# A change to a kernel

A Trainium2 kernel in raw Bass. Each change is traced through the code before it is run; then its result is given, and at the end why.

## The inputs

From the reference program:

~~~python
kernel_name = 'mk_adaln_d1_jaxref_r8_a8bb87'
~~~

The reference program's inputs, by name, type and shape:

~~~text
L0_attn_hidden_states: float32 [8, 512, 128]
L0_attn_in_proj_w: float32 [512, 128]
L0_attn_conv_w: float32 [256, 1, 4]
L0_attn_conv_b: float32 [256]
L0_attn_x_proj_w: float32 [40, 256]
L0_attn_dt_w: float32 [256, 8]
L0_attn_dt_b: float32 [256]
L0_attn_A_log: float32 [256, 16]
L0_attn_D: float32 [256]
L0_attn_out_proj_w: float32 [128, 256]
L0_ffn_router_w: float32 [128, 8]
L0_ffn_router_b: float32 [8]
L0_ffn_sw1: float32 [128, 256]
L0_ffn_sb1: float32 [256]
L0_ffn_sw2: float32 [256, 128]
L0_ffn_sb2: float32 [128]
L0_ffn_rw1: float32 [8, 128, 256]
L0_ffn_rb1: float32 [8, 256]
L0_ffn_rw2: float32 [8, 256, 128]
L0_ffn_rb2: float32 [8, 128]
L0_c: float32 [8, 128]
L0_wmod: float32 [128, 768]
~~~

## The kernel

This version passes the check below. Parts that the changes do not touch are left out, as marked.

~~~python
from contextlib import ExitStack
import concourse.bass as bass
from concourse import mybir
F32 = mybir.dt.float32
F32R = mybir.dt.float32r
ALU = mybir.AluOpType
ACT = mybir.ActivationFunctionType
AX = mybir.AxisListType
B, L, DM = 8, 512, 128
DI = 2 * DM
NS = 16
R = 8
KC = 4
E, H = 8, 256
P = 128
NT = L // P
Q = DI // P
HQ = H // P
NG = 4
NC = NS // NG
CH = NC * Q
M_UP = (E + 1) * HQ
GROUPS = 2
EG = E // GROUPS
DOWNS = GROUPS * NT
UN = 2 * CH
NU = NG // 2
EPS = 1e-5
GATE_MIN = 0.25
STATE_RING = 4
DECAY_RING = 8
AHEAD = 6
BC_RING = 2
MIX_AT = {8: (0,), 9: (1,), 10: (2,), 11: (3, 4), 12: (5,), 13: (6, 7)}
ROW_RB1, ROW_SB1, ROW_CONVB, ROW_DTB, ROW_D, ROWS = 0, 16, 18, 20, 22, 24
SA, CA, GA, SB, CB, GB = range(6)
class Batch:
    def __init__(self, index, parity):
        self.i = index
        self.p = parity
def adaln_mamba_moe_kernel(nc, x, in_proj_w, conv_w, conv_b, x_proj_w, dt_w, dt_b, a_log, d_skip,
                           out_proj_w, router_w, router_b, sw1, sb1, sw2, sb2, rw1, rb1, rw2, rb2,
                           cond, wmod, out):
    bc_dram = nc.dram_tensor("bc_rows", [B, 2 * NS, L], F32).ap()
    with ExitStack() as ctx:
        def sb(name, shape, dtype=F32):
            return ctx.enter_context(nc.sbuf_tensor(name, shape, dtype))
        def sem(name):
            return ctx.enter_context(nc.semaphore(name))
# ... lines 50 to 67 left out
        before = sb("before", [P, E, E], mybir.dt.bfloat16)
# ... lines 69 to 74 left out
        delta = sb("delta", [P, 2, Q, L])
        decay = sb("decay", [P, DECAY_RING, NU, L])
        state = sb("state", [P, STATE_RING, NU, L])
        bc = sb("bc", [P, BC_RING, 2, NG, L])
        gT_mix = sb("gT_mix", [P, NT * DI])
        g_soft = sb("g_soft", [P, Q, L])
        x1 = sb("x1", [P, NT, DM])
        h2 = sb("h2", [P, L])
        h2_hi = sb("h2_hi", [P, L], F32R)
        h2_lo = sb("h2_lo", [P, L], F32R)
        h1 = sb("h1", [P, M_UP, L])
        w9 = sb("w9", [P, NT, E + 1])
        out_sb = sb("out_sb", [P, NT, DM])
        table_scratch = sb("table_scratch", [P, 4])
        bn = sb("bn", [P, NT, 6])
        mean_var = sb("mean_var", [P, 2, NT, 2])
        rstd = sb("rstd", [P, 2, NT])
        router_stats = sb("router_stats", [P, 2 * NT + 1])
        rmax, rsum = router_stats[:, 0:NT], router_stats[:, NT:2 * NT]
        pace = router_stats[:, 2 * NT:2 * NT + 1]
        gT = gT_mix[:, :].rearrange("p (t c) -> p t c", t=NT)
        mix = gT_mix[:, :].rearrange("p (g e d) -> p g e d", g=2, e=EG)
        gt_eq = gT_mix[:, 0:2 * NT * E * E].rearrange("p (g t e j) -> p g t e j", g=2, t=NT, e=E)
        lg, ex, pr, rank = (gT_mix[:, k * NT * E:(k + 1) * NT * E].rearrange("p (t e) -> p t e", t=NT)
                            for k in range(2 * E, 2 * E + 4))
        xhat2 = out_sb
        turned = h2
        bcdt = rows[0:2 * NS + R, :]
        w9T = rows[64:64 + E + 1, :]
        dt_wT = small_w[0:2 * NS + R, :].rearrange("p (q d) -> p q d", q=Q)
        down_bias = small_w[64:64 + E + 1, 0:DM]
        raw = h1[:, :, :].rearrange("p m t -> p (m t)")
        in_raw = raw[:, 0:4 * DM].rearrange("p (j d) -> p j d", j=4)
        conv_raw = raw[:, 512:512 + Q * KC].rearrange("p (q k) -> p q k", q=Q)
        conv_in_raw = raw[:, 1024:2048].rearrange("p (q k d) -> p q k d", q=Q, k=KC)
        xp_raw = raw[0:2 * NS + R, 2048:2048 + DI]
        dt_raw = raw[:, 2560:2560 + Q * (2 * NS + R)].rearrange("p (q r) -> p q r", q=Q)
        out_raw = raw[:, 3072:3072 + DI]
        vec_raw = raw[0:ROWS, 3584:3584 + P]
        cond_raw = raw[0:B, 3712:3712 + DM]
        condT = raw[:, 3840:3840 + B]
        a_raw = raw[:, 3904:3904 + Q * NS].rearrange("p (q n) -> p q n", q=Q)
        wmod_sb = raw[:, 5120:5120 + 6 * DM]
        up_raw = raw[:, 5888:5888 + (E + 1) * H].rearrange("p (e h) -> p e h", e=E + 1)
        psum = ctx.enter_context(nc.psum_tensor("psum", [P, 8, 512], F32))
        Y = (psum[:, 0, :], psum[:, 1, :])
        IN = psum[:, 2:4, :]
        A = (psum[:, 4, :], psum[:, 5, :])
        OUTP = psum[:, 6, :]
        G_ROWS = psum[:, 6:8, :].rearrange("p a c -> p (a c)")
        MISC = psum[:, 7, :]
        MOD = psum[:, 6, 0:6 * B]
        cond_in = sem("condition_in")
        vec_in = sem("vectors_in")
        taps_in = sem("convolution_in")
        proj_in = sem("projections_in")
        experts_in = sem("experts_in")
        x_in = sem("x_in")
        x1_in = sem("residual_in")
        bc_stored = sem("bc_stored")
        b_in = [sem(f"b_in{i}") for i in range(BC_RING)]
        c_in = [sem(f"c_in{i}") for i in range(BC_RING)]
        out_stored = sem("out_stored")
        const_made = sem("const_made")
        raw_ready = sem("conv_scaled")
        set_mm = sem("setup_matmul")
        set_ev = sem("setup_evacuated")
        cond_silu = sem("cond_silu")
        gate_steps = sem("gate_steps")
        a_exp = sem("a_exp")
        bn_done = sem("bn_done")
        stats_done = sem("stats_done")
        rstd_eps = sem("rstd_eps")
        rstd_done = sem("rstd_done")
        xhat_done = sem("xhat_done")
        xT_done = sem("xT_done")
        h_done = sem("h_done")
        conv_done = sem("conv_done")
        xb_done = sem("xb_done")
        z_done = sem("z_done")
        zs_done = sem("zs_done")
        xproj_done = sem("xproj_done")
        bcdt_done = sem("bcdt_done")
        dt_done = sem("dt_done")
        sp_abs = sem("softplus_abs")
        sp_relu = sem("softplus_relu")
        delta_step = sem("delta_steps")
        sp_exp = sem("softplus_exp")
        sp_ln = sem("softplus_ln")
        delta_done = sem("delta_done")
        skip_done = sem("skip_done")
        du_done = sem("du_done")
        decay_done = sem("decay_done")
        input_done = sem("input_done")
        scan_done = sem("scan_done")
        read_done = sem("readout_done")
        yacc_done = sem("yacc_done")
        skip_acc = sem("skip_accumulated")
        gT_done = sem("gT_done")
        g_tr = sem("g_transposed")
        g_done = sem("g_done")
        oproj_done = sem("oproj_done")
        att_done = sem("attention_rows_done")
        attT_done = sem("attention_transposed")
        x1_done = sem("x1_done")
        bn2_done = sem("bn2_done")
        stats2_done = sem("stats2_done")
        rstd2_eps = sem("rstd2_eps")
        rstd2_done = sem("rstd2_done")
        xhat2_done = sem("xhat2_done")
        x1T_done = sem("x1T_done")
        h2_done = sem("h2_done")
        h2_high = sem("h2_high")
        h2_split = sem("h2_split")
        up_high = sem("up_high")
        up_split = sem("up_split")
        router_mm = sem("router_matmul")
        lg_step = sem("router_logits_steps")
        router_exp = sem("router_exp")
        prob_step = sem("router_prob_steps")
        w9_done = sem("weights_done")
        w9T_mm = sem("weights_transposed")
        w9T_done = sem("weightsT_done")
        up_done = sem("up_done")
        gelu_done = sem("gelu_done")
        down_done = sem("down_done")
        shared_done = sem("shared_done")
        mixmul_done = sem("mixmul_done")
        mixT_done = sem("mix_accumulated")
        acc_done = sem("expert_rows_done")
        accT_done = sem("experts_transposed")
        out_done = sem("out_done")
        silu_table = sem("silu_table_loaded")
        exp_table = sem("exp_table_loaded")
        gelu_table = sem("gelu_table_loaded")
        block = ctx.enter_context(nc.Block())
        def units_after(b, u):
            return b.i * UN + (u + 1)
        def unit(u):
            return u // (2 * Q), (u // 2) % Q, NU * (u % 2)
        CONSTS = 8
        EXPERT_LOADS = 8 * 16
        MM_COND, MM_MOD, MM_TAPS, MM_PROJ, MM_VEC = range(1, 6)
        EV_MOD, EV_TAPS, EV_PROJ, EV_VEC = range(1, 5)
        def mixed_after(a, j):
            return mixmul_done, DOWNS * a.i + j + 1
        UP_RING = (A[0], A[1], OUTP)
        def is_last(b):
            return isinstance(b.i, int) and b.i == B - 1
        def residual_tile(b):
            return x_sb[:, :, :] if is_last(b) else x1[:, :, :]
        def pipeline(eng, slots, setup=None):
            slots(None, None, None, Batch(0, 0))
            if setup:
                setup()
            slots(None, None, Batch(0, 0), Batch(1, 1))
            for i in range(B + 1):
                slots(*(Batch(k, k % 2) if 0 <= k < B else None for k in (i, i - 1, i + 1, i + 2)))
        @block.sync
        def _(sp):
            first = [
                (taps_in, in_raw, in_proj_w.rearrange("(j p) d -> p j d", p=P)),
                (taps_in, conv_raw, conv_w.rearrange("(q p) o k -> p q (o k)", p=P)),
                (proj_in, xp_raw[0:2 * NS, :], x_proj_w[R:R + 2 * NS, :]),
                (proj_in, xp_raw[2 * NS:2 * NS + R, :], x_proj_w[0:R, :]),
                (proj_in, out_raw, out_proj_w),
            ]
            experts = [
                (router_sb[:, :], router_w),
                (router_bias[:, :], router_b.partition_broadcast(P)),
                (up_raw[:, 0:E, :], rw1.rearrange("e d h -> d e h")),
                (up_raw[:, E, :], sw1),
                (down_w[:, 0:E, :, :], rw2.rearrange("e (q p) d -> p e q d", p=P)),
                (down_w[:, E, :, :], sw2.rearrange("(q p) d -> p q d", p=P)),
                (down_bias[0:E, :], rb2),
                (down_bias[E:E + 1, :], sb2.rearrange("(a d) -> a d", a=1)),
            ]
            sp.dma_start(x_sb[:, :, :], x[0].rearrange("(t p) d -> p t d", p=P)).then_inc(x_in, 16)
            for arrived, dst, src in first:
                sp.dma_start(dst, src).then_inc(arrived, 16)
            sp.wait_ge(const_made, CONSTS)
            sp.dma_start(dt_raw[:, :, 2 * NS:2 * NS + R],
                         dt_w.rearrange("(q p) r -> p q r", p=P)).then_inc(proj_in, 16)
            for dst, src in experts:
                sp.dma_start(dst, src).then_inc(experts_in, 16)
            def load_bc(b, pair):
                slot = pair % BC_RING
                for which, arrived in enumerate((b_in[slot], c_in[slot])):
                    if not (isinstance(b.i, int) and b.i * NC + pair < BC_RING):
                        sp.wait_ge(read_done if which else input_done,
                                   units_after(b, 2 * Q * (pair - BC_RING) + 2 * Q - 1))
                    src = bc_dram[b.i, which * NS + pair * NG:which * NS + (pair + 1) * NG, :]
                    sp.dma_start(bc[:, slot, which, :, :].rearrange("p n t -> p (n t)"),
                                 src.rearrange("n t -> (n t)").partition_broadcast(P)
                                 ).then_inc(arrived, 16)
            def load_x(m):
                sp.dma_start(x_sb[:, :, :], x[m.i].rearrange("(t p) d -> p t d", p=P)
                             ).then_inc(x_in, 16)
            def load_residual(b):
                sp.dma_start(residual_tile(b), x[b.i].rearrange("(t p) d -> p t d", p=P)
                             ).then_inc(x1_in, 16)
# ... lines 276 to 305 left out
        def _(pool):
# ... lines 307 to 319 left out
            def make_rstd(which, stats, eps_added, done, b):
                pool.wait_ge(stats, b.i + 1)
                pool.tensor_tensor(rstd[:, which, :], mean_var[:, which, :, 1], eps_tile,
                                   ALU.add).then_inc(eps_added, 1)
                pool.wait_ge(eps_added, b.i + 1)
                pool.tensor_tensor(rstd[:, which, :], rstd[:, which, :], minus_half,
                                   ALU.pow).then_inc(done, 1)
            def readout(b, u, paced=True):
                pair, q, first = unit(u)
                if u % (2 * Q) == 0:
                    pool.wait_ge(c_in[pair % BC_RING], b.i * 32 + 16 * (pair // BC_RING + 1))
                if paced:
                    pool.wait_ge(input_done, units_after(b, u + 1))
                pool.wait_ge(scan_done, units_after(b, u))
                pool.tensor_tensor(state[:, u % STATE_RING, :, :], state[:, u % STATE_RING, :, :],
                                   bc[:, pair % BC_RING, 1, first:first + NU, :],
                                   ALU.mult).then_inc(read_done, 1)
            def slots(b, a, n, m):
                if a:
                    readout(a, UN - 1, paced=b is not None)
                for u in range(UN - 1):
                    if b:
                        readout(b, u)
                    if a and u == 2:
                        make_rstd(1, stats2_done, rstd2_eps, rstd2_done, a)
                    if m and u == 5:
                        make_rstd(0, stats_done, rstd_eps, rstd_done, m)
            pipeline(pool, slots)
        @block.tensor
        def _(pe):
# ... lines 350 to 378 left out
            def y_start(b):
                if not (isinstance(b.i, int) and b.i == 0):
                    pe.wait_ge(gT_done, b.i)
                pe.wait_ge(skip_done, Q * b.i + Q)
                for q in range(Q):
                    for t in range(NT):
                        last = nc.tensor.matmul(Y[q][:, t * P:(t + 1) * P],
                                                skip[:, q, t * P:(t + 1) * P], ident[:, :],
                                                start=(t == 0), stop=False, is_transpose=True,
                                                skip_group_check=True)
                last.then_inc(skip_acc, 1)
            def y_add(b, u):
                _, q, _ = unit(u)
                pe.wait_ge(read_done, units_after(b, u))
                for s in range(NU):
                    for t in range(NT):
                        last = nc.tensor.matmul(Y[q][:, t * P:(t + 1) * P],
                                                state[:, u % STATE_RING, s, t * P:(t + 1) * P],
                                                ident[:, :], start=False,
                                                stop=(u in (UN - 3, UN - 1) and s == NU - 1),
                                                is_transpose=True, skip_group_check=True)
                last.then_inc(yacc_done, 1)
            def x_transpose(m, n, a):
                pe.wait_ge(xhat_done, m.i + 1)
                if a:
                    pe.wait_ge(w9T_done, a.i + 1)
                elif n:
                    pe.wait_ge(bcdt_done, n.i + 1)
                for t in range(NT):
                    last = nc.tensor.transpose(MISC[:, t * P:(t + 1) * P], x_sb[:, t, :], ident[:, :])
                last.then_inc(xT_done, 1)
# ... lines 410 to 422 left out
            def z_proj(n, half):
                pe.wait_ge(sp_abs, Q * n.i + half + 1)
                for t in range(2):
                    rows_of = KC - 1 + (2 * half + t) * P
                    last = nc.tensor.matmul(A[half][:, t * DI:(t + 1) * DI],
                                            h_sb[:, rows_of:rows_of + P],
                                            z_wT[:, :], start=True, stop=True)
                last.then_inc(z_done, 1)
            def x_proj(n):
                if isinstance(n.i, int) and n.i == 0:
                    pe.wait_ge(set_ev, EV_PROJ)
                pe.wait_ge(xb_done, Q * n.i + Q)
                for q in range(Q):
                    last = nc.tensor.matmul(MISC[0:2 * NS + R, :], xp_wT[:, q, :], du[:, n.p, q, :],
                                            start=(q == 0), stop=(q == Q - 1))
                last.then_inc(xproj_done, 1)
            def dt_proj(n, q):
                pe.wait_ge(bcdt_done, n.i + 1)
                nc.tensor.matmul(A[q], dt_wT[2 * NS:2 * NS + R, q, :],
                                 bcdt[2 * NS:2 * NS + R, :], start=True,
                                 stop=True).then_inc(dt_done, 1)
# ... lines 444 to 456 left out
            def out_proj(a):
                pe.wait_ge(g_done, a.i + 1)
                for q in range(Q):
                    last = nc.tensor.matmul(OUTP, out_wT[:, q, :], g_soft[:, q, :],
                                            start=(q == 0), stop=(q == Q - 1))
                last.then_inc(oproj_done, 1)
            def att_transpose(a):
                pe.wait_ge(att_done, a.i + 1)
                for t in range(NT):
                    last = nc.tensor.transpose(OUTP[:, t * DM:(t + 1) * DM],
                                               turned[:, t * P:(t + 1) * P], ident[:, :])
                last.then_inc(attT_done, 1)
            def keep_busy(a, n, count):
                if n:
                    pe.wait_ge(zs_done, 2 * n.i + 2)
                else:
                    pe.wait_ge(mixmul_done, DOWNS * a.i)
                for k in range(count):
                    nc.tensor.transpose(A[1][:, 0:P], ident[:, :], ident[:, :])
            def x1_transpose(a):
                pe.wait_ge(xhat2_done, a.i + 1)
                for t in range(NT):
                    last = nc.tensor.transpose(MISC[:, t * P:(t + 1) * P], xhat2[:, t, :], ident[:, :])
                last.then_inc(x1T_done, 1)
            def router(a):
                if isinstance(a.i, int) and a.i == 0:
                    pe.wait_ge(experts_in, EXPERT_LOADS)
                pe.wait_ge(h2_high, a.i + 1)
                for t in range(NT):
                    last = nc.tensor.matmul(MISC[:, t * E:(t + 1) * E], h2[:, t * P:(t + 1) * P],
                                            router_sb[:, :], start=True, stop=True)
                last.then_inc(router_mm, 1)
# ... lines 489 to 508 left out
            def weights_transpose(a):
                pe.wait_ge(w9_done, a.i + 1)
                pe.wait_ge(lg_step, 3 * a.i + 1)
                for t in range(NT):
                    last = nc.tensor.transpose(MISC[0:E + 1, t * P:(t + 1) * P], w9[:, t, :],
                                               ident[:, :])
                last.then_inc(w9T_mm, 1)
            def shared_down(a):
                pe.wait_ge(gelu_done, M_UP * a.i + M_UP)
                pe.wait_ge(w9T_done, a.i + 1)
                for q in range(HQ):
                    nc.tensor.matmul(OUTP, down_w[:, E, q, :], h1[:, E * HQ + q, :],
                                     start=(q == 0), stop=False, skip_group_check=True)
                nc.tensor.matmul(OUTP, down_bias[:, :], w9T[:, :], start=False, stop=False,
                                 skip_group_check=True).then_inc(shared_done, 1)
# ... lines 524 to 537 left out
            def mix_add(a, j):
                t = j % NT
                pe.wait_ge(*mixed_after(a, j))
                for e in range(EG):
                    last = nc.tensor.matmul(OUTP[:, t * P:(t + 1) * P], mix[:, j % 2, e, :],
                                            ident[:, :], start=False,
                                            stop=(j == DOWNS - 1 and e == EG - 1),
                                            is_transpose=True, skip_group_check=True)
                last.then_inc(mixT_done, 1)
            def acc_transpose(a):
                pe.wait_ge(acc_done, a.i + 1)
                for t in range(NT):
                    last = nc.tensor.transpose(OUTP[:, t * DM:(t + 1) * DM],
                                               turned[:, t * P:(t + 1) * P], ident[:, :])
                last.then_inc(accT_done, 1)
            def slots(b, a, n, m):
                if n:
                    conv_in(n, 0)
                if a:
                    y_add(a, UN - 3)
                if n:
                    conv_in(n, 1)
                if a:
                    y_add(a, UN - 2)
                    y_add(a, UN - 1)
                if n:
                    x_proj(n)
# ... lines 565 to 569 left out
                    out_proj(a)
                if n:
                    dt_proj(n, 0)
                if a:
                    att_transpose(a)
                if n:
                    dt_proj(n, 1)
                if b:
                    y_add(b, 0)
                if n:
                    z_proj(n, 0)
                    z_proj(n, 1)
                if b:
                    y_add(b, 1)
                if a:
                    keep_busy(a, n, 14)
                    x1_transpose(a)
                    keep_busy(a, n, 12)
                    router(a)
                for k in range(M_UP):
                    if a:
                        up(a, n, k)
                    if b and k in (2, 8, 14):
                        y_add(b, 2 + (k - 2) // 6)
                if a:
                    weights_transpose(a)
                    shared_down(a)
                    down(a, 0)
                if b:
                    y_add(b, 5)
                if a:
                    down(a, 1)
                if b:
                    y_add(b, 6)
                for u in range(8, UN - 2):
                    for j in MIX_AT[u]:
                        if a and j + 2 < DOWNS:
                            down(a, j + 2)
                        if a:
                            mix_add(a, j)
                    if m and u == 10:
                        x_transpose(m, n, a)
                    if b:
                        y_add(b, u - 1)
                if a:
                    acc_transpose(a)
            pipeline(pe, slots, setup)
        @block.scalar
        def _(act):
            loads = [
                (cond_in, cond_raw, cond),
                (cond_in, wmod_sb, wmod),
                (vec_in, vec_raw[ROW_RB1:ROW_SB1, :], rb1.rearrange("e (q p) -> (e q) p", p=P)),
                (vec_in, vec_raw[ROW_SB1:ROW_CONVB, :], sb1.rearrange("(q p) -> q p", p=P)),
                (vec_in, vec_raw[ROW_CONVB:ROW_DTB, :], conv_b.rearrange("(q p) -> q p", p=P)),
                (vec_in, vec_raw[ROW_DTB:ROW_D, :], dt_b.rearrange("(q p) -> q p", p=P)),
                (vec_in, vec_raw[ROW_D:ROWS, :], d_skip.rearrange("(q p) -> q p", p=P)),
                (vec_in, a_raw, a_log.rearrange("(q p) n -> p q n", p=P)),
            ]
            for arrived, dst, src in loads:
                act.dma_start(dst, src).then_inc(arrived, 16)
            act.wait_ge(set_mm, MM_COND)
            nc.scalar.activation(condT, psum[:, 2, 0:B], ACT.Silu).then_inc(cond_silu, 1)
            def setup():
                act.wait_ge(vec_in, 6 * 16)
                nc.scalar.activation(a_neg[:, :, :], a_raw, ACT.Exp).then_inc(a_exp, 1)
            def load_silu_table(n):
                if not (isinstance(n.i, int) and n.i == 0):
                    act.wait_ge(silu_table, n.i)
                nc.scalar.activation(table_scratch[:, 0:1], eps_tile[:, 0:1],
                                     ACT.Silu).then_inc(silu_table, 1)
            def load_gelu_table(a):
                if not (isinstance(a.i, int) and a.i == 0):
                    act.wait_ge(gelu_table, a.i)
                nc.scalar.activation(table_scratch[:, 2:3], eps_tile[:, 0:1],
                                     ACT.Gelu).then_inc(gelu_table, 1)
            def load_exp_table(a):
                if not (isinstance(a.i, int) and a.i == 0):
                    act.wait_ge(exp_table, a.i)
                nc.scalar.activation(table_scratch[:, 1:2], eps_tile[:, 0:1],
                                     ACT.Exp).then_inc(exp_table, 1)
            def decays(b, u):
                pair, q, first = unit(u)
                r = u % DECAY_RING
                if u == 0:
                    act.wait_ge(delta_done, Q * b.i + Q)
                if not (isinstance(b.i, int) and b.i == 0 and u < DECAY_RING):
                    act.wait_ge(scan_done, units_after(b, u - DECAY_RING))
                for s in range(NU):
                    k = pair * NG + first + s
                    last = nc.scalar.activation(decay[:, r, s, 1:L], delta[:, b.p, q, 1:L], ACT.Exp,
                                                scale=a_neg[:, q, k:k + 1])
                last.then_inc(decay_done, 1)
            def h_rows(n):
                act.wait_ge(xT_done, n.i + 1)
                if not (isinstance(n.i, int) and n.i == 0):
                    act.wait_ge(z_done, 2 * n.i)
                else:
                    act.wait_ge(set_ev, EV_MOD)
                nc.scalar.activation(h_sb[:, KC - 1:KC - 1 + L], MISC, ACT.Identity,
                                     scale=modT[:, 1, bass.ds(n.i, 1)],
                                     bias=modT[:, 0, bass.ds(n.i, 1)]).then_inc(h_done, 1)
            def x_silu(n, q):
                if q == 0 and not (isinstance(n.i, int) and n.i < 2):
                    act.wait_ge(input_done, (n.i - 1) * UN)
                if q == 0 and n.i == 0:
                    act.wait_ge(set_ev, EV_VEC)
                act.wait_ge(conv_done, Q * n.i + q + 1)
                nc.scalar.activation(du[:, n.p, q, :], A[q], ACT.Silu,
                                     bias=vec[:, ROW_CONVB + q:ROW_CONVB + q + 1]
                                     ).then_inc(xb_done, 1)
            def skip_term(n):
                act.wait_ge(delta_done, Q * n.i + Q)
                for q in range(Q):
                    act.wait_ge(xb_done, Q * n.i + q + 1)
                    nc.scalar.activation(skip[:, q, :], du[:, n.p, q, :], ACT.Identity,
                                         scale=vec[:, ROW_D + q:ROW_D + q + 1]).then_inc(skip_done, 1)
            def z_gate(n):
                if not (isinstance(n.i, int) and n.i < 2):
                    act.wait_ge(gT_done, n.i - 1)
                zs = z_silu[:, n.p, :, :].rearrange("p t c -> p (t c)")
                for j in range(2):
                    act.wait_ge(z_done, 2 * n.i + j + 1)
                    nc.scalar.activation(zs[:, j * 512:(j + 1) * 512], A[j],
                                         ACT.Silu).then_inc(zs_done, 1)
            def bcdt_rows(n):
                act.wait_ge(xproj_done, n.i + 1)
                if not (isinstance(n.i, int) and n.i == 0):
                    act.wait_ge(bc_stored, n.i * 16)
                    act.wait_ge(dt_done, Q * n.i)
                nc.scalar.activation(bcdt[:, :], MISC[0:2 * NS + R, :], ACT.Copy).then_inc(bcdt_done, 1)
            def softplus_relu(n, q):
                act.wait_ge(dt_done, Q * n.i + q + 1)
                nc.scalar.activation(delta[:, n.p, q, :], A[q], ACT.Relu,
                                     bias=vec[:, ROW_DTB + q:ROW_DTB + q + 1]).then_inc(sp_relu, 1)
            def softplus_abs(n, q, b):
                if b:
                    act.wait_ge(skip_acc, b.i + 1)
                act.wait_ge(dt_done, Q * n.i + q + 1)
                nc.scalar.activation(skip[:, q, :], A[q], ACT.Abs,
                                     bias=vec[:, ROW_DTB + q:ROW_DTB + q + 1]).then_inc(sp_abs, 1)
            def softplus_exp(n, a):
                act.wait_ge(sp_abs, Q * n.i + Q)
                if a:
                    act.wait_ge(oproj_done, a.i + 1)
                elif n.i > 0:
                    act.wait_ge(delta_done, Q * n.i)
                nc.scalar.activation(g_soft[:, :, :], skip[:, :, :], ACT.Exp,
                                     scale=-1.0).then_inc(sp_exp, 1)
            def softplus_log(n):
                act.wait_ge(sp_exp, n.i + 1)
                nc.scalar.activation(skip[:, :, :], g_soft[:, :, :], ACT.Ln,
                                     bias=1.0).then_inc(sp_ln, 1)
            def g_rows(a, n):
                act.wait_ge(g_tr, a.i + 1)
                act.wait_ge(delta_done, Q * a.i + 2 * Q if n or isinstance(a.i, int) and a.i < B - 1
                            else Q * B)
                nc.scalar.activation(g_soft[:, :, :].rearrange("p q t -> p (q t)"), G_ROWS,
                                     ACT.Copy).then_inc(g_done, 1)
            def att_rows(a):
                act.wait_ge(oproj_done, a.i + 1)
                nc.scalar.activation(turned[:, :], OUTP, ACT.Copy,
                                     scale=gateT[:, 0, bass.ds(a.i, 1)]).then_inc(att_done, 1)
            def mix_scaled(a, j):
                group, t = j // NT, j % NT
                if j == 0:
                    act.wait_ge(w9_done, a.i + 1)
                act.wait_ge(down_done, DOWNS * a.i + j + 1)
                if j >= 2:
                    act.wait_ge(mixT_done, DOWNS * a.i + j - 1)
                for e in range(EG):
                    last = nc.scalar.activation(mix[:, j % 2, e, :],
                                                A[j % 2][:, e * DM:(e + 1) * DM], ACT.Copy,
                                                scale=w9[:, t, group * EG + e:group * EG + e + 1])
                last.then_inc(mixmul_done, 1)
            def acc_rows(a):
                act.wait_ge(mixT_done, DOWNS * a.i + DOWNS)
                nc.scalar.activation(turned[:, :], OUTP, ACT.Copy,
                                     scale=gateT[:, 1, bass.ds(a.i, 1)]).then_inc(acc_done, 1)
            def h2_rows(a):
                act.wait_ge(x1T_done, a.i + 1)
                nc.scalar.activation(h2[:, :], MISC, ACT.Identity, scale=modT[:, 3, bass.ds(a.i, 1)],
                                     bias=modT[:, 2, bass.ds(a.i, 1)]).then_inc(h2_done, 1)
                nc.scalar.activation(h2_hi[:, :], MISC, ACT.Identity,
                                     scale=modT[:, 3, bass.ds(a.i, 1)],
                                     bias=modT[:, 2, bass.ds(a.i, 1)]).then_inc(h2_high, 1)
            def router_e(a):
                act.wait_ge(lg_step, 3 * a.i + 3)
                nc.scalar.activation(ex[:, :, :], lg[:, :, :], ACT.Exp).then_inc(router_exp, 1)
            def weights_out(a):
                act.wait_ge(w9T_mm, a.i + 1)
                if not (isinstance(a.i, int) and a.i == 0):
                    act.wait_ge(shared_done, a.i)
                nc.scalar.activation(w9T[:, :], MISC[0:E + 1, :], ACT.Copy).then_inc(w9T_done, 1)
            def gelu(a, m):
                act.wait_ge(up_done, M_UP * a.i + m + 1)
                if m == 0 and not (isinstance(a.i, int) and a.i == 0):
                    act.wait_ge(down_done, DOWNS * a.i)
                bias = ROW_RB1 + m
                nc.scalar.activation(h1[:, m, :], UP_RING[m % 3], ACT.Gelu,
                                     bias=vec[:, bias:bias + 1]).then_inc(gelu_done, 1)
            def slots(b, a, n, m):
                if n:
                    load_silu_table(n)
                    x_silu(n, 0)
                    x_silu(n, 1)
                    bcdt_rows(n)
                if a:
                    g_rows(a, n)
                    att_rows(a)
                for q in range(Q):
                    if n:
                        softplus_relu(n, q)
                        softplus_abs(n, q, b)
                if n and n.i > 0:
                    z_gate(n)
                if n:
                    softplus_exp(n, a)
                if a:
                    load_exp_table(a)
                    h2_rows(a)
                if b:
                    decays(b, AHEAD)
                    decays(b, AHEAD + 1)
                if a:
                    router_e(a)
                    load_gelu_table(a)
                    for k in range(M_UP):
                        gelu(a, k)
                    weights_out(a)
                if n:
                    softplus_log(n)
                if b:
                    decays(b, AHEAD + 2)
                for j in range(DOWNS - 1):
                    if b:
                        decays(b, AHEAD + 3 + j)
                    if n and j in (4, 5):
                        decays(n, j - 4)
                    if m and j == 6:
                        h_rows(m)
                    if a:
                        mix_scaled(a, j)
                if n:
                    decays(n, 2)
                if a:
                    mix_scaled(a, DOWNS - 1)
                    acc_rows(a)
                if n:
                    skip_term(n)
                    for u in range(3, AHEAD):
                        decays(n, u)
                    if n.i == 0:
                        z_gate(n)
            pipeline(act, slots, setup)
        @block.vector
        def _(dve):
            nc.vector.memset(h_sb[:, 0:KC - 1], 0.0)
            nc.vector.memset(decay[:, :, :, 0:1], 0.0)
            def setup():
                dve.wait_ge(taps_in, 2 * 16)
                for q in range(Q):
                    for k in range(KC):
                        last = nc.vector.tensor_scalar(conv_in_raw[:, q, k, :], in_raw[:, q, :],
                                                       conv_raw[:, q, k:k + 1], None, ALU.mult)
                last.then_inc(raw_ready, 1)
                dve.wait_ge(set_mm, MM_MOD)
                for j in range(4):
                    last = nc.vector.tensor_scalar(modT[:, j, :], MOD[:, j * B:(j + 1) * B],
                                                   float(j % 2), None, ALU.add)
                last.then_inc(set_ev, 1)
                raw_gates = MOD[:, 4 * B:6 * B].rearrange("p (g b) -> p g b", g=2)
                nc.vector.tensor_scalar(gate_sign[:, :, :], raw_gates, 0.0, 2.0, ALU.is_ge,
                                        ALU.mult).then_inc(gate_steps, 1)
                nc.vector.tensor_scalar(gateT[:, :, :], raw_gates, -1.0, GATE_MIN, ALU.mult,
                                        ALU.max).then_inc(gate_steps, 1)
                dve.wait_ge(gate_steps, 2)
                nc.vector.tensor_tensor(gateT[:, :, :], gateT[:, :, :], raw_gates,
                                        ALU.max).then_inc(gate_steps, 1)
                dve.wait_ge(gate_steps, 3)
                nc.vector.scalar_tensor_tensor(out=gateT[:, :, :], in0=gate_sign[:, :, :],
                                               scalar=-1.0, in1=gateT[:, :, :], op0=ALU.add,
                                               op1=ALU.mult).then_inc(gate_steps, 1)
                dve.wait_ge(set_mm, MM_TAPS)
                for q in range(Q):
                    last = nc.vector.tensor_copy(
                        conv_in_wT[:, q, :, :].rearrange("p k c -> p (k c)"), psum[:, 4 + q, :])
                last.then_inc(set_ev, 1)
                dve.wait_ge(set_mm, MM_PROJ)
                nc.vector.tensor_copy(z_wT[:, :], psum[:, 0, 0:DI])
                nc.vector.tensor_copy(out_wT[:, :, :].rearrange("p q d -> p (q d)"),
                                      psum[:, 0, DI:2 * DI])
                nc.vector.tensor_copy(small_w[0:2 * NS + R, :], psum[0:2 * NS + R, 1, 0:DI])
                for q in range(Q):
                    last = nc.vector.tensor_copy(xp_wT[:, q, :],
                                                 psum[:, 1, DI + q * 64:DI + q * 64 + 2 * NS + R])
                last.then_inc(set_ev, 1)
                dve.wait_ge(set_mm, MM_VEC)
                nc.vector.tensor_copy(vec[:, :], psum[:, 3, 0:ROWS]).then_inc(set_ev, 1)
                dve.wait_ge(a_exp, 1)
                nc.vector.tensor_scalar(a_neg[:, :, :], a_neg[:, :, :], -1.0, None, ALU.mult)
            def stats(n):
                dve.wait_ge(x_in, 16 * n.i + 16)
                for t in range(NT):
                    last = nc.vector.bn_stats(bn[:, t, :], x_sb[:, t, :])
                last.then_inc(bn_done, 1)
                dve.wait_ge(bn_done, n.i + 1)
                nc.vector.memset(pace, 0.0)
                for t in range(NT):
                    last = nc.vector.bn_aggr(mean_var[:, 0, t, :], bn[:, t, :])
                last.then_inc(stats_done, 1)
            def xhat(n):
                dve.wait_ge(rstd_done, n.i + 1)
                for t in range(NT):
                    last = nc.vector.tensor_scalar(x_sb[:, t, :], x_sb[:, t, :],
                                                   mean_var[:, 0, t, 0:1], rstd[:, 0, t:t + 1],
                                                   ALU.subtract, ALU.mult)
                last.then_inc(xhat_done, 1)
            def make_delta(n):
                e = g_soft[:, :, :]
                d = delta[:, n.p, :, :]
                dve.wait_ge(sp_relu, Q * n.i + Q)
                dve.wait_ge(sp_exp, n.i + 1)
                nc.vector.tensor_tensor(d, d, e, ALU.add).then_inc(delta_step, 1)
                dve.wait_ge(delta_step, 3 * n.i + 1)
                dve.wait_ge(sp_ln, n.i + 1)
                nc.vector.tensor_scalar(e, e, 1.0, 1.0, ALU.add,
                                        ALU.subtract).then_inc(delta_step, 1)
                dve.wait_ge(delta_step, 3 * n.i + 2)
                nc.vector.tensor_tensor(d, d, e, ALU.subtract).then_inc(delta_step, 1)
                dve.wait_ge(delta_step, 3 * n.i + 3)
                for q in range(Q):
                    nc.vector.tensor_tensor(delta[:, n.p, q, :], delta[:, n.p, q, :],
                                            skip[:, q, :], ALU.add).then_inc(delta_done, 1)
            def delta_x(n):
                dve.wait_ge(delta_done, Q * n.i + Q)
                dve.wait_ge(xproj_done, n.i + 1)
                dve.wait_ge(skip_done, Q * n.i + Q)
                nc.vector.tensor_tensor(du[:, n.p, :, :], du[:, n.p, :, :], delta[:, n.p, :, :],
                                        ALU.mult).then_inc(du_done, 1)
            def scan_input(b, u):
                pair, q, first = unit(u)
                if u == 0:
                    dve.wait_ge(du_done, b.i + 1)
                if u % (2 * Q) == 0:
                    dve.wait_ge(b_in[pair % BC_RING], b.i * 32 + 16 * (pair // BC_RING + 1))
                if not (isinstance(b.i, int) and b.i == 0 and u == 0):
                    dve.wait_ge(scan_done, units_after(b, u - 1))
                nc.vector.tensor_tensor(IN, bc[:, pair % BC_RING, 0, first:first + NU, :],
                                        du[:, b.p, q:q + 1, :].broadcast_to([P, NU, L]),
                                        ALU.mult).then_inc(input_done, 1)
            def scan(b, u):
                dve.wait_ge(decay_done, units_after(b, u))
                if not (isinstance(b.i, int) and b.i == 0 and u < STATE_RING):
                    dve.wait_ge(yacc_done, units_after(b, u - STATE_RING))
                dve.wait_ge(input_done, units_after(b, u))
                nc.vector.tensor_tensor_scan(
                    state[:, u % STATE_RING, :, :].rearrange("p n t -> p (n t)"),
                    decay[:, u % DECAY_RING, :, :].rearrange("p n t -> p (n t)"),
                    IN.rearrange("p n t -> p (n t)"), 0.0, ALU.mult, ALU.add).then_inc(scan_done, 1)
            def gate_y(a):
                dve.wait_ge(yacc_done, units_after(a, UN - 1))
                dve.wait_ge(zs_done, 2 * a.i + 2)
                if not (isinstance(a.i, int) and a.i == 0):
                    dve.wait_ge(mixT_done, DOWNS * a.i)
                nc.vector.tensor_tensor(
                    gT.rearrange("p t (q c) -> p q t c", q=Q),
                    psum[:, 0:2, :].rearrange("p q (t c) -> p q t c", t=NT),
                    z_silu[:, a.p, :, :].rearrange("p t (q c) -> p q t c", q=Q),
                    ALU.mult).then_inc(gT_done, 1)
            def residual(a):
                x1_tile = residual_tile(a)
                dve.wait_ge(x1_in, 16 * a.i + 16)
                dve.wait_ge(attT_done, a.i + 1)
                nc.vector.tensor_tensor(x1_tile, OUTP.rearrange("p (t d) -> p t d", t=NT), x1_tile,
                                        ALU.add).then_inc(x1_done, 1)
                dve.wait_ge(x1_done, a.i + 1)
                for t in range(NT):
                    last = nc.vector.bn_stats(bn[:, t, :], x1_tile[:, t, :])
                last.then_inc(bn2_done, 1)
                dve.wait_ge(bn2_done, a.i + 1)
                nc.vector.memset(pace, 0.0)
                for t in range(NT):
                    last = nc.vector.bn_aggr(mean_var[:, 1, t, :], bn[:, t, :])
                last.then_inc(stats2_done, 1)
            def x1hat(a):
                x1_tile = residual_tile(a)
                dve.wait_ge(rstd2_done, a.i + 1)
                if not (isinstance(a.i, int) and a.i == 0):
                    dve.wait_ge(out_stored, 16 * a.i)
                for t in range(NT):
                    last = nc.vector.tensor_scalar(xhat2[:, t, :], x1_tile[:, t, :],
                                                   mean_var[:, 1, t, 0:1], rstd[:, 1, t:t + 1],
                                                   ALU.subtract, ALU.mult)
                last.then_inc(xhat2_done, 1)
            def logits(a):
                if isinstance(a.i, int) and a.i == 0:
                    dve.wait_ge(experts_in, EXPERT_LOADS)
                dve.wait_ge(router_mm, a.i + 1)
                dve.wait_ge(g_tr, a.i + 1)
                nc.vector.tensor_tensor(lg[:, :, :], MISC[:, 0:NT * E].rearrange("p (t e) -> p t e", t=NT),
                                        router_bias[:, :].unsqueeze(1).broadcast_to([P, NT, E]),
                                        ALU.add).then_inc(lg_step, 1)
                dve.wait_ge(lg_step, 3 * a.i + 1)
                nc.vector.tensor_reduce(rmax, lg[:, :, :], AX.X, ALU.max).then_inc(lg_step, 1)
                dve.wait_ge(lg_step, 3 * a.i + 2)
                nc.vector.tensor_tensor(lg[:, :, :], lg[:, :, :],
                                        rmax.unsqueeze(2).broadcast_to([P, NT, E]),
                                        ALU.subtract).then_inc(lg_step, 1)
            def top2(a):
                k = 8 * a.i
                dve.wait_ge(router_exp, a.i + 1)
                nc.vector.tensor_reduce(rsum, ex[:, :, :], AX.X, ALU.add).then_inc(prob_step, 1)
                dve.wait_ge(prob_step, k + 1)
                nc.vector.reciprocal(rmax, rsum).then_inc(prob_step, 1)
                dve.wait_ge(prob_step, k + 2)
                nc.vector.tensor_tensor(pr[:, :, :], ex[:, :, :],
                                        rmax.unsqueeze(2).broadcast_to([P, NT, E]),
                                        ALU.mult).then_inc(prob_step, 1)
                dve.wait_ge(prob_step, k + 3)
                mine = pr[:, :, :].unsqueeze(3).broadcast_to([P, NT, E, E])
                other = pr[:, :, :].unsqueeze(2).broadcast_to([P, NT, E, E])
                nc.vector.tensor_tensor(gt_eq[:, 1, :, :, :], other, mine, ALU.is_equal
                                        ).then_inc(prob_step, 1)
                nc.vector.tensor_tensor(gt_eq[:, 0, :, :, :], other, mine, ALU.is_gt
                                        ).then_inc(prob_step, 1)
                dve.wait_ge(prob_step, k + 5)
                nc.vector.tensor_tensor(
                    gt_eq[:, 1, :, :, :], gt_eq[:, 1, :, :, :],
                    before[:, :, :].unsqueeze(1).broadcast_to([P, NT, E, E]),
                    ALU.mult).then_inc(prob_step, 1)
                dve.wait_ge(prob_step, k + 6)
                nc.vector.tensor_tensor(gt_eq[:, 0, :, :, :], gt_eq[:, 0, :, :, :],
                                        gt_eq[:, 1, :, :, :], ALU.add).then_inc(prob_step, 1)
                dve.wait_ge(prob_step, k + 7)
                nc.vector.tensor_reduce(rank[:, :, :], gt_eq[:, 0, :, :, :], AX.X,
                                        ALU.add).then_inc(prob_step, 1)
                dve.wait_ge(prob_step, k + 8)
                nc.vector.scalar_tensor_tensor(out=w9[:, :, 0:E], in0=rank[:, :, :], scalar=1.5,
                                               in1=pr[:, :, :], op0=ALU.is_lt,
                                               op1=ALU.mult).then_inc(w9_done, 1)
            def split_up_weights():
                dve.wait_ge(experts_in, EXPERT_LOADS)
                nc.vector.tensor_copy(up_hi[:, :, :], up_raw).then_inc(up_high, 1)
                dve.wait_ge(up_high, 1)
                nc.vector.tensor_tensor(up_lo[:, :, :], up_raw, up_hi[:, :, :].bitcast(F32),
                                        ALU.subtract).then_inc(up_split, 1)
            def split_h2(a):
                dve.wait_ge(h2_high, a.i + 1)
                if not (isinstance(a.i, int) and a.i == 0):
                    dve.wait_ge(up_done, M_UP * a.i)
                nc.vector.tensor_tensor(h2_lo[:, :], h2[:, :], h2_hi[:, :].bitcast(F32),
                                        ALU.subtract).then_inc(h2_split, 1)
            def finish(a):
                dve.wait_ge(accT_done, a.i + 1)
                nc.vector.tensor_tensor(out_sb[:, :, :], OUTP.rearrange("p (t d) -> p t d", t=NT),
                                        residual_tile(a), ALU.add).then_inc(out_done, 1)
            def slots(b, a, n, m):
# ... lines 1028 to 1069 left out
                if n:
                    make_delta(n)
                for u in range(8, UN):
                    if b:
                        scan_input(b, u)
                    if a:
                        if u == UN - 1:
                            finish(a)
                    if b:
# ... lines 1079 to 1082 left out
_INS = ["L0_attn_hidden_states", "L0_attn_in_proj_w", "L0_attn_conv_w", "L0_attn_conv_b",
# ... lines 1084 to 1087 left out
_OUTS = [((B, L, DM), "float32")]
def kernel(**inputs):
# ... lines 1090 to 1095 left out
    for name in _INS:
        a = _np.ascontiguousarray(inputs[name])
        arrays[f"in_{name}_dram"] = a
        args.append(nc.dram_tensor(f"in_{name}_dram", a.shape, _mybir.dt.from_np(a.dtype),
                                   kind="ExternalInput").ap())
    for i, (shape, dtype) in enumerate(_OUTS):
        dt = _mybir.dt.from_np(_np.dtype(dtype))
        args.append(nc.dram_tensor(f"out_{i}_dram", shape, dt, kind="ExternalOutput").ap())
# ... lines 1104 to 1107 left out
~~~

## The check

Each version is built for the chip and then run in the instruction-level simulator with its race detector on. The run must end, and the outputs must be finite and agree with the reference within bounds. A version can fail by a data race, a semaphore race, a deadlock, NaN or inf, wrong values, a read of memory that it has not written, or a refusal by the build. The simulator fills memory that was never written with NaN and refuses most reads of bytes that still belong to an earlier tile.

## Change 1, to the kernel above

~~~diff
--- before.py
+++ after.py
@@ -804,6 +804,8 @@
                 for j in range(DOWNS - 1):
                     if b:
                         decays(b, AHEAD + 3 + j)
+                    if n and j == 3:
+                        skip_term(n)
                     if n and j in (4, 5):
                         decays(n, j - 4)
                     if m and j == 6:
@@ -816,7 +818,6 @@
                     mix_scaled(a, DOWNS - 1)
                     acc_rows(a)
                 if n:
-                    skip_term(n)
                     for u in range(3, AHEAD):
                         decays(n, u)
                     if n.i == 0:
~~~

### Trace

1. The diff has two hunks, both in the ACT `slots`.
 - Hunk 1 adds `if n and j == 3: skip_term(n)` in the `range(DOWNS - 1)` loop, after `decays(b, AHEAD + 3 + j)` and before `mix_scaled(a, 3)`.
 - Hunk 2 removes the later `skip_term(n)`, which stood after `acc_rows(a)` and before `decays(n, 3)`.
 - Touched: SBUF `skip`, `du[:, n.p]` and `vec` (read), and semaphores `delta_done`, `xb_done`, `skip_done`. No PSUM bank, shape or constant changes.

2. Does the call still run exactly once per batch? GROUPS=2 and NT=4 give DOWNS=8, so `range(7)` contains j=3. The old call needed only `n`, and so does the new one. n takes 0 in the second prologue call, then 1 to 7 for i=0..6, then None for i=7 and 8. `skip_done` therefore reaches Q*n.i+2 = 2, 4, ..., 16 as before.

3. What must be finished before `skip` is overwritten?
 - Its earlier contents are |x| from `softplus_abs`, read by `softplus_exp` on ACT, and then the log that `softplus_log` writes.
 - The log is read by DVE in `make_delta`: `skip[:, q, :], ALU.add).then_inc(delta_done, 1)`, once per q.
 - `skip_term` opens with `act.wait_ge(delta_done, Q * n.i + Q)`. For n=0 that is 2 and for n=3 it is 8, so both adds are complete.
 - The wait moved along with the function. The `sp_exp` and `sp_ln` writes lie behind the same chain, since `make_delta` waits for both.

4. Could PE still be reading the previous batch's `skip`? `y_start(b)` reads it and increments `skip_acc`. In the same slot, `softplus_abs(n, q, b)` waits `skip_acc, b.i + 1` ahead of the first overwrite. It precedes j=3 on ACT's strict FIFO, so that write-after-read stays ordered. For n=0 there is no b and no earlier reader.

5. Are the operands ready at j=3? `du[:, n.p, q, :]` is written by `x_silu` at the head of the slot, and the `xb_done, Q * n.i + q + 1` wait covers it. The `ROW_D` rows of `vec` follow `set_ev, EV_VEC`, which `x_silu` waited on for batch 0. The later overwrite of `du` is in `delta_x`, behind `dve.wait_ge(skip_done, Q * n.i + Q)`. An earlier increment only lets that wait pass sooner, and only after the reads it stands for.

6. Does an earlier `skip_done` release `y_start` too early? `y_start(b)` also waits `gT_done, b.i`, meaning the previous batch's Y has been read by `gate_y`, and Y is banks 0 and 1. That guard is independent of `skip_done`. ACT alone increments `skip_done`, and batch n+1's increments follow `skip_acc` of batch n, so each wait keeps one set of satisfying increments.

7. Can the earlier block on `delta_done` close a cycle?
 - ACT now stops before `mix_scaled(a, 3)`. Previously the first stop on this count was `decays(n, 0)` at j=4, whose u=0 branch also waits `delta_done, Q * b.i + Q`.
 - So the only work newly held behind it is `mix_scaled(a, 3)`. Everything that yields `delta_done` must not need that.
 - `make_delta(n)` needs `sp_relu`, `sp_exp` and `sp_ln`, all issued earlier on ACT.
 - On DVE it precedes the loop `range(8, UN)`, so scans 8 to 15 and `finish` come after it.

8. What do the scans ahead of `make_delta` need, supposing u=0..7? `decays` through 12 have been issued by j=3. Decay 12 itself waits only for scan 4. `scan(7)` waits `yacc_done` of unit 3, and `y_add(b, 3)` comes at k=8 of PE's `up` loop, before `down(a, 0)` and all `mix_add`. None uses mix 3. Lines 1028 to 1069 of the DVE slots are left out, so the exact order there cannot be confirmed; no printed producer in this chain waits on `mixmul_done` of j=3.

9. First trip, n=0 with a and b None: `softplus_log(0)`, then j=3 waits `delta_done` 2. `h_rows(m)` at j=6 already stood behind the j=4 wait, so its position relative to that stop is unchanged. `z_gate(0)` follows later, with `z_proj` needing only `sp_abs`.

10. What lost its ordering at the old place? `decays(n, 3..5)` reads `delta` and `a_neg`, not `skip`. Their `delta_done` wait occurs at `decays(n, 0)`. `mix_scaled` touches `mix`, A and `w9`, so its buffers are disjoint from `skip`.

11. Weighing: the riskiest access is the earlier write of `skip`, closed by the `delta_done` wait inside `skip_term`. The residual doubt is a cycle through the unseen DVE lines, which the former j=4 wait leaves very little room for. The forecast is a pass with unchanged values.

Verdict before the run: it passes the check (chance of passing: 94 in 100).

### Result

The version failed with a data race.

~~~text
RaceCondition: Single-core race (core 0)
READ(decay) without proper synchronization with prior op WRITE(decay) which is Activation instruction #71, but this READ is only synchronized with Activation instructions through #70.
Prior Instruction I-4425 : ACT Activation wait:S[scan_done]>=7 out=[dt.float32@decay_set+6145:[[8192, 128], [1, 511]]] in=[dt.float32@delta_set+513:[[2048, 128], [1, 511]], 0, dt.float32@a_neg_set+28:[[32, 128], [1, 1]], 0] func=ActivationFunctionType.Exp 
Current Instruction I-6031 : DVE TensorScalarPtr wait:S[input_done]>=15 out=[dt.float32@state_set+2048:[[4096, 128], [1, 1024]]] in=[dt.float32@decay_set+6144:[[8192, 128], [1, 1024]], 0, dt.float32@psum_set+1024:[[4096, 128], [1, 1024]]] op0=AluOpType.mult reverse0=False op1=AluOpType.add reverse1=False apply_transpose=False is_tensor_scalar_addr=False is_scalar_tensor_tensor=True is_tensor_tensor_scan=True negate_second_output=False  update:S[scan_done]++1
~~~

## Trying a fix

The message's scan waits `input_done` 15 and reads `decay` from 6144, so it is batch 0, unit 14, ring slot 6. ACT #71 is the first half of `decays(b, 14)`. ACT's order is `decays(b, 13)`, `decays(n, 0)`, `decays(b, 14)`, `decays(n, 1)`, `decays(b, 15)`, giving `decay_done` 14 to 18. `scan(b, 14)` waits 15, which `decays(n, 0)`, ending at #70, supplies. Unit 15 waits 16 but needs 18. The miscount is older than the change: `delta_x(n)`, likely placed before this scan, waited for a `skip_done` that followed both decays. Moving `skip_term(n)` to j=3 removed that cover. A repair must count the interleaved increments, 1 for unit 14 and 2 for unit 15, except in the last batch, which has no `n`. The wait in `scan` is the place, since it leaves the moved call alone.

~~~diff
--- before.py
+++ after.py
@@ -921,5 +921,6 @@
                                         ALU.mult).then_inc(input_done, 1)
             def scan(b, u):
-                dve.wait_ge(decay_done, units_after(b, u))
+                early = 0 if is_last(b) else max(0, u - 13)
+                dve.wait_ge(decay_done, units_after(b, u) + early)
                 if not (isinstance(b.i, int) and b.i == 0 and u < STATE_RING):
                     dve.wait_ge(yacc_done, units_after(b, u - STATE_RING))
~~~

Units 14 and 15 now wait for 16 and 18 past the batch's base, exactly their own increments; units up to 13 and the last batch keep their counts. `decays(b, 14)` and `decays(b, 15)` need scans 6 and 7, and `decays(n, 0)` needs `make_delta(n)`, which precedes these scans, so no cycle shows. The remaining risk is another ordering that the late `skip_done` lent to left-out lines; the printed consumers have their own waits. Chance of passing: 91 in 100.

The patched version passed the check.

The run confirms that waits of 16 and 18 past the batch's base cure the fault; neither count was tested alone, and the patched version was not run on a chip. They add no surplus order and give up no part of the change. "A repair must count the interleaved increments" is too strong: issuing both of b's decays before `decays(n, 0)` in the ACT loop would also serve. Where `delta_x(n)` stands remains a guess at left-out lines.

## Why change 1 failed

A wait on a count names a producer only while increments come in the order that the threshold assumes. `units_after` assumes whole batches one after another, and ACT's loop interleaves two. This rule comes from the code's count; the Trainium skill's overview says engines are ordered only through semaphores. Before the change, the late `skip_done` likely hid the short count.

On a chip the scan could read unit 6's stale decay: harm, not run.

The trace in hindsight. No step counted `decay_done`. Step 5 went wrong: "An earlier increment only lets that wait pass sooner, and only after the reads it stands for." It assumed that `skip_done` vouched for `skip_term`'s own reads alone. At its old place the increment also vouched for every ACT instruction before it.

Step 10 asked what lost its ordering, but compared only buffers that ACT itself uses, and never looked at DVE's reads of `decay`. Step 1's list of what the moved call touches is true; `decay_done` is not on it, because the move exposes that count without touching it.

Step 7 did name `decays(n, 0)` at j = 4. Listing the increments around it against the threshold in `scan` would have shown the short count. With a None in that slot, no other printed wait of DVE on an ACT increment ahead of the scan covers unit 14's decay, which points to `skip_done` as the protection.

Step 7 was also wrong that "the only work newly held behind it is `mix_scaled(a, 3)`": `decays(b, 13)` at j = 4 comes before `decays(n, 0)`, so it is newly held too. That is harmless here, since `make_delta(n)` precedes the loop `range(8, UN)` and so does not need scan 13. The counts in steps 2, 3 and 8 hold.

To carry over. When an increment moves earlier on an in-order engine, list the instructions it used to follow and find which consumers relied on it for those. Recount any semaphore that two interleaved batches share against each wait's threshold.
